# A change to a kernel

A Trainium2 kernel in raw Bass. Each change is traced through the code before it is run; then its result is given, and at the end why.

## The inputs

From the reference program:

~~~python
kernel_name = 'mk_seq_postln_d1_jaxref_r2_00dda2'
_drawn_inputs = setup_inputs
def setup_inputs(seed: int=0):
    np.random.seed(seed)
    _w = jnp.asarray
    def _L0_attn_setup():
        import jax, jax.numpy as jnp
        import numpy as np
        HEADS = 16
        NUM_LANDMARKS = 64
        PINV_ITERS = 6
        D_MODEL = 512
        def _moore_penrose_pinv(x, num_iters):
            m = x.shape[-1]
            I = jnp.eye(m, dtype=x.dtype)
            V = x
            for _ in range(num_iters):
                KV = x @ V
                V = 0.25 * V @ (13.0 * I - KV @ (15.0 * I - KV @ (7.0 * I - KV)))
            return V
        key = jax.random.key(seed)
        k1, k2, k3 = jax.random.split(key, 3)
        b, n, d = (4, 2048, D_MODEL)
        hidden_states = jax.random.normal(k1, (b, n, d), dtype=jnp.float32)
        Wqkv = jax.random.normal(k2, (d, 3 * d), dtype=jnp.float32) * 0.02
        bqkv = jnp.zeros((3 * d,), dtype=jnp.float32)
        Wout = jax.random.normal(k3, (d, d), dtype=jnp.float32) * 0.02
        bout = jnp.zeros((d,), dtype=jnp.float32)
        return {'hidden_states': hidden_states, 'Wqkv': Wqkv, 'bqkv': bqkv, 'Wout': Wout, 'bout': bout}
    _L0_attn_in = _L0_attn_setup()
    def _L0_ffn_setup():
        import jax, jax.numpy as jnp
        import numpy as np
        INT8_MAX = 127.0
        def _absmax_scale(x, axes):
            amax = jnp.max(jnp.abs(x), axis=axes, keepdims=True)
            return jnp.maximum(amax, 1e-12) / INT8_MAX
        key = jax.random.key(seed)
        k1, k2 = jax.random.split(key)
        lhs = jax.random.normal(k1, (4, 4096, 512), dtype=jnp.float32)
        rhs = jax.random.normal(k2, (512, 512), dtype=jnp.float32)
        return {'lhs': lhs, 'rhs': rhs}
    _L0_ffn_in = _L0_ffn_setup()
    _d = {'L0_attn_hidden_states': _L0_attn_in['hidden_states'], 'L0_attn_Wqkv': _L0_attn_in['Wqkv'], 'L0_attn_bqkv': _L0_attn_in['bqkv'], 'L0_attn_Wout': _L0_attn_in['Wout'], 'L0_attn_bout': _L0_attn_in['bout'], 'L0_ffn_rhs': _L0_ffn_in['rhs']}
    _x0 = _d['L0_attn_hidden_states']
    _d['L0_attn_hidden_states'] = jax.random.normal(jax.random.fold_in(jax.random.key(seed), 1), (8, 2048, 512), dtype=_x0.dtype)
    del _x0
    return _d
def setup_inputs(seed=0):
    import zlib
    import numpy as np
    out = dict(_drawn_inputs(seed))
    spreads = {'L0_attn_bqkv': (0.0, 0.1), 'L0_attn_bout': (0.0, 0.278)}
    factors = {'L0_attn_Wqkv': 6.864}
    for name, (base, spread) in spreads.items():
        noise = np.random.default_rng([zlib.crc32(name.encode()), seed]).standard_normal(out[name].shape)
        drawn = base * np.exp(spread * noise) if base else spread * noise
        out[name] = jnp.asarray(drawn.astype(out[name].dtype))
    for name, factor in factors.items():
        out[name] = (out[name] * factor).astype(out[name].dtype)
    return out
~~~

## The kernel

This version passes the check below. Parts that the changes do not touch are left out, as marked.

~~~python
from contextlib import ExitStack
import concourse.bass as bass
from concourse import mybir
F32 = mybir.dt.float32
F32R = mybir.dt.float32r
BF16 = mybir.dt.bfloat16
ALU = mybir.AluOpType
ACT = mybir.ActivationFunctionType
X = mybir.AxisListType.X
RMAX = bass.bass_isa.ReduceOp.max
P = 128
BATCH, N, D = 8, 2048, 512
HEADS, LM, DH = 16, 64, 32
ITERS = 6
KC = D // P
TILES = N // P
CH = 4
G = HEADS * DH // P
PAIRS = HEADS // 2
SEG = N // LM
# ... lines 21 to 23 left out
DUOS = N // 256
FIRST, SECOND, LAST = 0, 1, DUOS - 1
TURNS = DUOS - 3
PINV = ["KT"] + ["AT", "AN", "C", "E", "V"] * ITERS
# ... lines 28 to 76 stand in the diff
    def __init__(self, engine, sem, batch, per_batch):
        self.engine, self.sem, self.start = engine, sem, batch * per_batch
        self.n, self.loop = 0, 0
    def enter(self, per_turn):
        self.before, self.per_turn = self.n, per_turn
# ... lines 82 to 88 left out
def build(nc, x_in, wqkv, bqkv, wout, bout, rhs, out):
    ctx = ExitStack()
    with ctx:
        def sb(name, shape, dt=F32, stack=ctx):
            return stack.enter_context(nc.sbuf_tensor(name, shape, dt))
        def ps(name, cols):
            return ctx.enter_context(nc.psum_tensor(name, [P, cols], F32))
        def sem(name):
            return ctx.enter_context(nc.semaphore(name))
        XH, XL = (sb(n, [P, KC, N], F32R) for n in ("XH", "XL"))
        WQH, WQL, WKH, WKL = (sb(n, [P, KC, D], F32R) for n in ("WQH", "WQL", "WKH", "WKL"))
        WSH, WSL = (sb(n, [P, KC, D], F32R) for n in ("WSH", "WSL"))
        QRHS = sb("QRHS", [P, KC, D], BF16)
        RSC = sb("RSC", [P, D])
        BOUT = sb("BOUT", [P, D])
        IDENT = sb("IDENT", [P, P])
        EYE = sb("EYE", [P, LM])
        BIAS = sb("BIAS", [P, 3 * G])
        KLH, KLL, QLH, QLL = (sb(n, [P, G, 256], F32R) for n in ("KLH", "KLL", "QLH", "QLL"))
# ... lines 108 to 121 left out
        with ExitStack() as start:
            RAWW = sb("RAWW", [P, KC, 3 * D], F32, start)
            RAWO = sb("RAWO", [P, KC, D], F32, start)
            RAWR = sb("RAWR", [P, KC, D], F32, start)
            RAMAX = sb("RAMAX", [P, D], F32, start)
            RALL = sb("RALL", [P, D], F32, start)
            RINV = sb("RINV", [P, D], F32, start)
        with ExitStack() as phase1:
# ... lines 130 to 143 stand in the diff
            MX2 = sb("MX2", [P, PAIRS], F32, phase1)
            SM2 = sb("SM2", [P, PAIRS], F32, phase1)
        XR1 = E3[:, :].rearrange("p (s d) -> p s d", s=4)
        with ExitStack() as phase2:
            MH, ML = (sb(n, [P, PAIRS, P], F32R, phase2) for n in ("MH", "ML"))
            QH, QL = (sb(n, [P, G, 256], F32R, phase2) for n in ("QH", "QL"))
            PR = sb("PR", [P, 2, HEADS * LM], F32, phase2)
            ATH, ATL = (sb(n, [P, PAIRS, 256], F32R, phase2) for n in ("ATH", "ATL"))
            OH, OL = (sb(n, [P, G, 256], F32R, phase2) for n in ("OH", "OL"))
            XR = sb("XR", [P, 2, D], F32, phase2)
            YB = sb("YB", [P, 2, D], F32, phase2)
            X1 = sb("X1", [P, 2, D], F32, phase2)
            ZB = sb("ZB", [P, 2, D], F32, phase2)
            QT = sb("QT", [P, 2, KC, P], BF16, phase2)
        SBANK = ps("SBANK", 2048)
        WORK = [ps("WORK0", 512), ps("WORK1", 512)]
        EB = [ps("EB0", 512), ps("EB1", 512)]
        AVB, PIB = EB
# ... lines 162 to 164 left out
        o_t = out.rearrange("b (t p) d -> (b t) p d", p=P)
        raw_in, w_hi, w_lo, w_out, w_kept = (sem(n) for n in ("raw_in", "w_hi", "w_lo", "w_out", "w_kept"))
        r_max, r_all, const_done, start_done = (sem(n) for n in ("r_max", "r_all", "const_done", "start_done"))
        x_loaded = [sem(f"x_loaded{s}") for s in range(4)]
        xr_loaded = [sem(f"xr_loaded{s}") for s in range(2)]
        stored = [sem(f"stored{s}") for s in range(2)]
        w_loaded = sem("w_loaded")
        xt_ready, xt_hi, xt_lo, xs_done, xs_hi, xs_lo = (sem(n) for n in (
# ... lines 173 to 179 stand in the diff
        et_ready, et_hi, et_lo = (sem(n) for n in ("et_ready", "et_hi", "et_lo"))
        av_ready, yc_act, yc_dve, yt_ready, y_done = (sem(n) for n in (
            "av_ready", "yc_act", "yc_dve", "yt_ready", "y_done"))
        m_ready, m_zero, m_hi, m_lo = (sem(n) for n in ("m_ready", "m_zero", "m_hi", "m_lo"))
        q_ready, q_hi, q_lo = (sem(n) for n in ("q_ready", "q_hi", "q_lo"))
        b_ready, b_sub, b_exp, b_sum, b_norm = (sem(n) for n in ("b_ready", "b_sub", "b_exp", "b_sum", "b_norm"))
        c_ready, c_hi, c_lo = (sem(n) for n in ("c_ready", "c_hi", "c_lo"))
        d_ready, d_hi, d_lo = (sem(n) for n in ("d_ready", "d_hi", "d_lo"))
# ... lines 188 to 190 left out
        f_ready, z_read, z_sum, z_stat, z_rstd, o_done = (sem(n) for n in (
            "f_ready", "z_read", "z_sum", "z_stat", "z_rstd", "o_done"))
        dve_own, pool_own, rhs_own = (sem(n) for n in ("dve_own", "pool_own", "rhs_own"))
        def m_block(m, q, h):
            r = slice(64 * h, 64 * h + 64)
            at = 64 * q + 32 * h
# ... lines 197 to 208 left out
        def _(sp):
# ... lines 210 to 212 left out
            sp.dma_start(BIAS[:], bqkv.rearrange("(t p) -> p t", p=P), allow_slow_non_contiguous=True).then_inc(raw_in, 16)
            sp.dma_start(BOUT[:], bout.rearrange("(a d) -> a d", a=1).to_broadcast([P, D])).then_inc(raw_in, 16)
            for n, (dram, count) in enumerate(((wo_d, 1), (wv_d, 4))):
                sp.wait_ge(w_hi, count)
                sp.dma_start(dram[0], WSH[:].bitcast(F32)).then_inc(w_kept, 16)
                sp.wait_ge(w_lo, count)
                sp.dma_start(dram[1], WSL[:].bitcast(F32)).then_inc(w_kept, 16)
# ... lines 220 to 228 stand in the diff
                    sp.dma_start(XR1[:, t % 4, :], x_t[bass.ds(tiles_before + t, 1)].rearrange("a p d -> p (a d)")
                                 ).then_inc(x_loaded[t % 4], 16)
                sp.wait_ge(v_ready, b * (G * CH) + G * CH)
                sp.dma_start(WSH[:].bitcast(F32), wo_d[0]).then_inc(w_loaded, 16)
                sp.dma_start(WSL[:].bitcast(F32), wo_d[1]).then_inc(w_loaded, 16)
                sp.wait_ge(m_lo, b + 1)
                def load(i):
                    for s in range(2):
                        t = b * TILES + i * 2 + s
# ... lines 238 to 259 stand in the diff
        @block.gpsimd
        def _(pool):
            n = 0
            def constant(instruction):
# ... lines 264 to 346 left out
        def _(pe):
            def mm3(out_ap, lh, ll, rh, rl, start, stop):
                nc.tensor.matmul(out_ap, lh, rh, start=start, stop=False)
                nc.tensor.matmul(out_ap, lh, rl, start=False, stop=False)
                return nc.tensor.matmul(out_ap, ll, rh, start=False, stop=stop)
# ... lines 352 to 354 left out
            with pe.Fori(0, BATCH) as b:
                def work(step_):
                    last = WORK_LAST[step_]
                    if last is not None:
# ... lines 359 to 368 stand in the diff
                            pe.wait_ge(y_done, b * PAIRS + at[0] + 1)
                    return WORK[WORK_BANK[step_]]
                def queries(i, half):
                    if half == 0 and i is not FIRST:
                        pe.wait_ge(b_sub, b * TILES + i * 2 - 1)
                    for k in range(2):
                        g = 2 * half + k
                        for kc in range(KC):
                            mm = mm3(SBANK[:, half * 512 + k * 256:half * 512 + (k + 1) * 256],
                                     WQH[:, kc, g * P:(g + 1) * P], WQL[:, kc, g * P:(g + 1) * P],
# ... lines 379 to 390 stand in the diff
                        mm.then_inc(xt_ready, 1)
                    elif kind == "K":
                        _, g, c = st
                        w = work(st)
                        pe.wait_ge(xt_lo, b * TILES + 4 * c + 4)
                        for kc in range(KC):
                            ws, xs = (kc, slice(g * P, (g + 1) * P)), (kc, slice(c * 512, (c + 1) * 512))
                            mm = mm3(w[:], WKH[:, ws[0], ws[1]], WKL[:, ws[0], ws[1]], XH[:, xs[0], xs[1]],
                                     XL[:, xs[0], xs[1]], kc == 0, kc == KC - 1)
                        mm.then_inc(k_ready, 1)
                    elif kind == "V":
                        _, g, c = st
# ... lines 403 to 406 left out
                        for kc in range(KC):
                            ws, xs = (kc, slice(g * P, (g + 1) * P)), (kc, slice(c * 512, (c + 1) * 512))
                            mm = mm3(w[:], WSH[:, ws[0], ws[1]], WSL[:, ws[0], ws[1]], XH[:, xs[0], xs[1]],
                                     XL[:, xs[0], xs[1]], kc == 0, kc == KC - 1)
                        mm.then_inc(v_ready, 1)
                    elif kind == "VT":
                        _, g, c = st
                        w = work(st)
                        pe.wait_ge(v_out, b * (G * CH) + g * CH + c + 1)
                        for k in range(4):
# ... lines 417 to 431 stand in the diff
                            cols = slice((p % 2) * P, (p % 2) * P + P)
                            mm = mm3(SBANK[:, p * P:(p + 1) * P], QLH[:, p // 2, cols], QLL[:, p // 2, cols],
                                     KLH[:, p // 2, cols], KLL[:, p // 2, cols], True, True)
                        mm.then_inc(sim2_ready, 1)
                    elif kind == "S":
                        _, p, c = st
# ... lines 438 to 443 left out
                        cols, toks = slice((p % 2) * P, (p % 2) * P + P), slice(c * 512, (c + 1) * 512)
                        mm3(SBANK[:, toks], QLH[:, g, cols], QLL[:, g, cols], KTH[:, toks], KTL[:, toks],
                            True, True).then_inc(s_ready, 1)
                    elif kind == "ET":
                        _, p, c = st
                        w = work(st)
                        pe.wait_ge(s_exp, b * (PAIRS * CH) + p * CH + c + 1)
                        for k in range(4):
                            at = c * 512 + k * P
                            mm = nc.tensor.transpose(w[:, k * P:(k + 1) * P], E3[:, at:at + P], IDENT[:])
                        mm.then_inc(et_ready, 1)
                    elif kind == "AV":
                        _, p, c = st
                        if c == 0:
                            if p:
                                pe.wait_ge(yc_dve, b * PAIRS + p)
                            pe.wait_ge(vt_lo, b * (G * CH) + (p // 2 + 1) * CH)
# ... lines 461 to 470 stand in the diff
                        w = work(st)
                        pe.wait_ge(yc_dve, b * PAIRS + p + 1)
                        nc.tensor.transpose(w[:, 0:P], YS[:], IDENT[:]).then_inc(yt_ready, 1)
                    elif kind == "PINV":
                        _, k, what = st
# ... lines 476 to 482 left out
                        for p in range(PAIRS):
                            for h in range(2):
                                r = slice(64 * h, 64 * h + 64)
                                mm = nc.tensor.matmul(PIB[r, p * LM:(p + 1) * LM], left[r, p, :],
                                                      EYE[r, :] if right is None else right[r, p, :],
# ... lines 488 to 495 stand in the diff
                        settle_pe()
                        for p in range(PAIRS):
                            for h in range(2):
                                r = slice(64 * h, 64 * h + 64)
# ... lines 500 to 506 stand in the diff
                            pe.wait_ge(q_lo, (b * DUOS + i) * 4 + 4)
                        elif mid:
                            pe.wait_ge(c_lo, (b * DUOS + i - 1) * 4 + 2)
                        for g in range(G):
                            q = (g, slice(s * P, (s + 1) * P))
                            mm = mm3(SBANK[:, s * 1024 + g * 256:s * 1024 + (g + 1) * 256], QH[:, q[0], q[1]],
                                     QL[:, q[0], q[1]], KLH[:, g, :], KLL[:, g, :], True, True)
                        mm.then_inc(b_ready, 1)
                    def turn(s):
# ... lines 516 to 519 left out
                        for c in range(KC):
                            mm = nc.tensor.transpose(w[:, c * P:(c + 1) * P], YB[:, s, c * P:(c + 1) * P], IDENT[:])
                        mm.then_inc(ft_ready, 1)
                    def ffn(s):
                        pe.wait_ge(qt_done, b * TILES + (i - 2) * 2 + s + 1)
                        for c in range(KC):
                            mm = nc.tensor.matmul(EB[s][:], QT[:, s, c, :], QRHS[:, c, :], start=c == 0, stop=c == KC - 1)
                        mm.then_inc(f_ready, 1)
# ... lines 528 to 533 stand in the diff
                        for k in range(2):
                            g = 2 * half + k
                            for q in range(2):
                                p = 2 * g + q
                                mm = mm3(w[:, k * 256:(k + 1) * 256], MH[:, p, :], ML[:, p, :], ATH[:, p, :],
                                         ATL[:, p, :], q == 0, q == 1)
                        mm.then_inc(d_ready, 1)
                    def project(s):
# ... lines 542 to 546 left out
                        for g in range(G):
                            mm = mm3(EB[s][:], OH[:, g, s * P:(s + 1) * P], OL[:, g, s * P:(s + 1) * P],
# ... lines 549 to 593 left out
        def _(act):
            act.wait_ge(raw_in, 80)
            nc.scalar.copy(WSH[:], RAWO[:]).then_inc(w_hi, 1)
            nc.scalar.copy(WQH[:], RAWW[:, :, 0:D]).then_inc(w_hi, 1)
            nc.scalar.copy(WKH[:], RAWW[:, :, D:2 * D]).then_inc(w_hi, 1)
            act.wait_ge(w_kept, 32)
            nc.scalar.copy(WSH[:], RAWW[:, :, 2 * D:3 * D]).then_inc(w_hi, 1)
# ... lines 601 to 609 stand in the diff
                        act.wait_ge(b_ready, b * TILES + i * 2)
                    for k in range(2):
                        g = 2 * half + k
                        nc.scalar.activation(QH[:, g, :], SBANK[:, half * 512 + k * 256:half * 512 + (k + 1) * 256],
                                             ACT.Identity, bias=BIAS[:, g:g + 1]).then_inc(q_hi, 1)
                for st in STEPS:
                    kind = st[0]
                    w = WORK[WORK_BANK[st]] if st in WORK_BANK else None
# ... lines 618 to 625 stand in the diff
                        nc.scalar.activation(KTH[:, c * 512:(c + 1) * 512], w[:], ACT.Identity,
                                             bias=BIAS[:, G + g:G + g + 1]).then_inc(k_hi, 1)
                    elif kind == "V":
                        _, g, c = st
                        n = g * CH + c
                        act.wait_ge(v_ready, b * (G * CH) + n + 1)
                        act.wait_ge(vt_ready, b * (G * CH) + n)
                        nc.scalar.activation(VST[:], w[:], ACT.Identity,
                                             bias=BIAS[:, 2 * G + g:2 * G + g + 1]).then_inc(v_out, 1)
                    elif kind == "VT":
                        _, g, c = st
                        act.wait_ge(vt_ready, b * (G * CH) + g * CH + c + 1)
# ... lines 638 to 650 stand in the diff
                                nc.scalar.copy(hi[r, :, i * LM:(i + 1) * LM], LMS[r, q * G:(q + 1) * G, :]
                                               ).then_inc(lm_hi, 1)
                    elif kind == "SIM2":
                        act.wait_ge(sim2_sub, b + 1)
                        nc.scalar.activation(KN[:], KN[:], ACT.Exp, scale=SCALE).then_inc(sim2_exp, 1)
                    elif kind == "PINV" and st[2] in ("KT", "AT", "V"):
                        _, k, what = st
# ... lines 658 to 661 left out
                    elif kind == "EXP":
                        _, p, c = st
# ... lines 664 to 669 left out
                    elif kind == "ET":
                        _, p, c = st
# ... lines 672 to 677 left out
                    elif kind == "YC":
                        p = st[1]
                        act.wait_ge(av_ready, b * (PAIRS * CH) + (p + 1) * CH)
                        if p:
# ... lines 682 to 689 stand in the diff
                        for q in range(2):
                            for h in range(2):
                                dst, src = m_block(MH, q, h)
                                nc.scalar.copy(dst, src).then_inc(m_hi, 1)
                def step(i, new, mid, old):
# ... lines 695 to 699 left out
                    def exps(s):
                        act.wait_ge(b_sub, b * TILES + i * 2 + s + 1)
                        nc.scalar.activation(PR[:, s, :], PR[:, s, :], ACT.Exp, scale=SCALE).then_inc(b_exp, 1)
                    def attended(half):
                        act.wait_ge(d_ready, (b * DUOS + i - 1) * 2 + half + 1)
                        act.wait_ge(e_ready, b * TILES + (i - 1) * 2)
                        nc.scalar.copy(OH[:, 2 * half:2 * half + 2, :], WORK[half][:].rearrange("p (k m) -> p k m", k=2)
                                       ).then_inc(d_hi, 1)
                    def second_norm(s):
# ... lines 709 to 714 stand in the diff
                        if old:
                            act.wait_ge(z_sum, t - 1)
                        nc.scalar.activation(X1[:, s, :], YB[:, s, :], ACT.Identity, bias=NMR[:, s:s + 1],
                                             scale=RSTD[:, s:s + 1]).then_inc(x1_done, 1)
# ... lines 719 to 737 left out
                    if new and i is not LAST:
                        queries(i + 1, 0)
                    if old:
                        second_norm(0)
# ... lines 742 to 747 stand in the diff
                        queries(i + 1, 1)
                    if new:
                        turned(0, 0)
                        turned(0, 1)
                    if mid:
# ... lines 753 to 764 left out
        def _(dve):
            sub = ALU.subtract
# ... lines 767 to 777 left out
            for c in range(KC):
                first(nc.vector.tensor_tensor(RAWR[:, c, :], RAWR[:, c, :], RINV[:], ALU.mult))
            first(nc.vector.tensor_scalar(RAWR[:], RAWR[:], MAGIC, None, ALU.add))
            nc.vector.tensor_scalar(QRHS[:], RAWR[:], -MAGIC, None, ALU.add).then_inc(start_done, 1)
            dve.wait_ge(const_done, CONSTANTS)
            dve.wait_ge(w_kept, 64)
# ... lines 784 to 792 stand in the diff
                        g = 2 * half + k
                        nc.vector.scalar_tensor_tensor(QL[:, g, :], SBANK[:, half * 512 + k * 256:half * 512 + (k + 1) * 256],
                                                       BIAS[:, g:g + 1], QH[:, g, :].bitcast(F32), ALU.add, sub
                                                       ).then_inc(q_lo, 1)
                for st in STEPS:
                    kind = st[0]
                    bank = WORK_BANK.get(st)
# ... lines 800 to 811 stand in the diff
                        dve.wait_ge(k_hi, b * (G * CH) + g * CH + c + 1)
                        nc.vector.scalar_tensor_tensor(KTL[:, toks], w[:], BIAS[:, G + g:G + g + 1],
                                                       KTH[:, toks].bitcast(F32), ALU.add, sub).then_inc(k_lo, 1)
                    elif kind == "VT":
                        _, g, c = st
# ... lines 817 to 825 stand in the diff
                                dve.wait_ge(lm_hi, b * 8 + 4 * q + i + 1)
                                nc.vector.tensor_tensor(lo[r, :, i * LM:(i + 1) * LM], LMS[r, q * G:(q + 1) * G, :],
# ... lines 828 to 833 stand in the diff
                                   [:, :, 64 * h:64 * h + 64]) for h in range(2)]
                        for r, sims2 in blocks:
                            link(nc.vector.tensor_reduce(MX2[r, :], sims2, X, ALU.max))
                        for r, sims2 in blocks:
                            ins = nc.vector.tensor_tensor(KN[r], sims2, spread(MX2[r, :], 64, PAIRS, LM), sub)
# ... lines 839 to 842 left out
                        nc.vector.tensor_tensor(KN[:], KN[:], spread(SM2[:], P, PAIRS, LM), ALU.mult).then_inc(kn_done, 1)
                    elif kind == "PINV" and st[2] in ("AN", "C", "E"):
                        _, k, what = st
                        dve.wait_ge(pinv_ready, b * len(PINV) + k + 1)
                        out_, times = {"AN": (T1, 7.0), "C": (T2, 15.0), "E": (T1, 13.0)}[what]
# ... lines 848 to 857 stand in the diff
                        _, p, c = st
                        dve.wait_ge(et_hi, b * (PAIRS * CH) + p * CH + c + 1)
                        nc.vector.tensor_tensor(ETB[:, c % 2, :, P:2 * P], w[:].rearrange("p (k m) -> p k m", k=4),
                                                ETB[:, c % 2, :, 0:P].bitcast(F32), sub).then_inc(et_lo, 1)
                    elif kind == "YC":
# ... lines 863 to 865 left out
                    elif kind == "YT":
                        p = st[1]
                        dve.wait_ge(s_exp, b * (PAIRS * CH) + (p + 1) * CH)
                        link(nc.vector.tensor_reduce(R3S[:, p:p + 1], R3[:, p, :], X, ALU.add))
                        link(nc.vector.reciprocal(R3S[:, p:p + 1], R3S[:, p:p + 1]))
                        dve.wait_ge(yt_ready, b * PAIRS + p + 1)
                        for h in range(2):
                            r, at = slice(64 * h, 64 * h + 64), 64 * (p % 2) + 32 * h
# ... lines 874 to 881 stand in the diff
                                dve.wait_ge(m_hi, b * 4 + 4)
                                dst, src = m_block(ML, q, h)
                                ins = nc.vector.tensor_tensor(dst, src, m_block(MH, q, h)[0].bitcast(F32), sub)
                        ins.then_inc(m_lo, 1)
                def step(i, new, mid, old):
                    def shift(s):
                        t = b * TILES + i * 2 + s
                        sims = SBANK[:, s * 1024:(s + 1) * 1024].rearrange("p (h m) -> p h m", m=LM)
# ... lines 890 to 999 left out
~~~

## The check

Each version is built for the chip and then run in the instruction-level simulator with its race detector on. The run must end, and the outputs must be finite and agree with the reference within bounds. A version can fail by a data race, a semaphore race, a deadlock, NaN or inf, wrong values, a read of memory that it has not written, or a refusal by the build. The simulator fills memory that was never written with NaN and refuses most reads of bytes that still belong to an earlier tile.

## Change 1, to the kernel above

~~~diff
--- before.py
+++ after.py
@@ -28,49 +28,48 @@
 PINV_ACT = [sum(w in ("KT", "AT", "V") for w in PINV[:k]) for k in range(len(PINV) + 1)]
 PINV_DVE = [k - a for k, a in enumerate(PINV_ACT)]
 def phase1_steps():
-    steps = [("XT", t) for t in range(4)]
-    for c in range(1, CH):
-        steps += [("K", 0, c - 1), ("XT", 4 * c), ("V", 0, c - 1), ("XT", 4 * c + 1), ("XT", 4 * c + 2),
-                  ("VT", 0, c - 1), ("XT", 4 * c + 3)]
-    steps += [("LM",), ("K", 0, CH - 1), ("V", 0, CH - 1), ("SIM2",), ("VT", 0, CH - 1)]
-    steps += [("S", 0, c) for c in range(CH)] + [("MAX", 0)]
     pinv = list(enumerate(PINV))
     def inverse():
         return [("PINV", *pinv.pop(0))] if pinv else []
-    steps += [("EXP", 0, c) for c in range(CH)] + inverse()
+    steps = [("XT", t) for t in range(4)]
+    for c in range(1, CH):
+        steps += [("K", 0, c - 1)] + [("XT", 4 * c + k) for k in range(4)]
+    steps += [("V", 0, 0), ("LM",), ("K", 0, CH - 1), ("VT", 0, 0), ("LMT",)]
+    steps += [("V", 0, 1), ("VT", 0, 1), ("SIM2",)]
+    for c in range(CH):
+        steps += [("S", 0, c), ("M", 0, c)]
+    steps += [("V", 0, 2), ("MAX", 0)] + inverse() + [("EXP", 0, c) for c in range(CH)] + [("VT", 0, 2)]
     for p in range(PAIRS):
         g, more = p // 2, p + 1 < PAIRS
-        if p % 2 and g + 1 < G:
-            steps += [("K", g + 1, c) for c in range(CH)]
-        if more:
-            steps += [("S", p + 1, c) for c in range(CH)]
-        steps += [("ET", p, 0)]
-        if p:
-            steps += [("YT", p - 1)]
-        if more:
-            steps += [("MAX", p + 1)]
+        yt = [("YT", p - 1)] if p else []
+        sims = [[("S", p + 1, c), ("M", p + 1, c)] if more else [] for c in range(CH)]
+        top = [("MAX", p + 1)] if more else []
+        exps = [("EXP", p + 1, c) for c in range(CH)] if more else []
+        if p % 2:
+            if more:
+                fill = [[("K", g + 1, c)] for c in range(CH)]
+            else:
+                fill = [[("Q", 0)], [], [("Q", 1)], []]
+            steps += [("ET", p, 0)] + fill[0] + [("ET", p, 1)] + yt + fill[1] + [("AV", p, 0), ("ET", p, 2)]
+            steps += fill[2] + inverse() + [("AV", p, 1), ("ET", p, 3)] + fill[3] + inverse()
+            steps += [("AV", p, 2)] + sims[0] + sims[1] + inverse() + sims[2] + sims[3] + [("AV", p, 3), ("YC", p)]
+            if more:
+                steps += [("V", g + 1, 0)] + top + inverse() + [("VT", g + 1, 0)] + exps
+        else:
+            v, vt = ([[(kind, g, c)] if ("V", g, c) not in steps else [] for c in range(CH)] for kind in ("V", "VT"))
+            steps += [("ET", p, 0)] + v[1] + inverse() + [("ET", p, 1)] + vt[1] + yt + [("AV", p, 0)] + sims[0] + sims[1]
+            steps += v[2] + [("ET", p, 2)] + inverse() + sims[2] + sims[3] + vt[2] + [("AV", p, 1)] + v[3]
+            steps += [("ET", p, 3)] + top + inverse() + vt[3] + [("AV", p, 2)] + inverse() + exps
+            steps += [("AV", p, 3), ("YC", p)]
+    while pinv:
         steps += inverse()
-        for c in range(CH):
-            if c + 1 < CH:
-                steps += [("ET", p, c + 1)]
-            if more:
-                steps += [("EXP", p + 1, c)]
-            steps += [("AV", p, c)]
-            if c + 1 < CH:
-                steps += inverse()
-        steps += [("YC", p)]
-        if p % 2 and g + 1 < G:
-            steps += [("V", g + 1, 0)]
-            for c in range(CH):
-                steps += [("V", g + 1, c + 1)] if c + 1 < CH else []
-                steps += [("VT", g + 1, c)]
-    assert not pinv
-    return steps + [("Q",), ("YT", PAIRS - 1), ("MFIN",)]
+    assert len(set(steps)) == len(steps)
+    return steps + [("YT", PAIRS - 1), ("MFIN",)]
 STEPS = phase1_steps()
-RING = [s for s in STEPS if s[0] in ("XT", "K", "V", "VT", "LM", "ET", "YT")]
+RING = [s for s in STEPS if s[0] in ("K", "V", "VT", "ET", "YT")]
 WORK_BANK = {s: n % 2 for n, s in enumerate(RING)}
 WORK_LAST = {s: RING[n - 2] if n >= 2 else None for n, s in enumerate(RING)}
-DVE_BATCH, DVE_LOOP = 124, 12
+DVE_BATCH, DVE_LOOP = 132, 12
 POOL_BATCH, POOL_LOOP = 96, 12
 CONSTANTS = 14
 class Chain:
@@ -130,14 +129,15 @@
             KTH, KTL = (sb(n, [P, N], F32R, phase1) for n in ("KTH", "KTL"))
             VH, VL = (sb(n, [P, TILES, P], F32R, phase1) for n in ("VH", "VL"))
             E3 = sb("E3", [P, N], F32, phase1)
+            VST = sb("VST", [P, D], F32, phase1)
+            XS = sb("XS", [P, KC, LM], F32, phase1)
+            XSB = sb("XSB", [P, KC, 2 * LM], F32R, phase1)
+            LMS = sb("LMS", [P, 2 * G, LM], F32, phase1)
+            YS = sb("YS", [P, P], F32, phase1)
             ETB = sb("ETB", [P, 2, 4, 2 * P], F32R, phase1)
             KN, VTI, ATI, T1, T2 = (sb(n, [P, PAIRS, LM], F32, phase1) for n in ("KN", "VTI", "ATI", "T1", "T2"))
-            VST = sb("VST", [P, D], F32, phase1)
-            XS = sb("XS", [P, KC, LM], F32, phase1)
-            XSH, XSL = (sb(n, [P, KC, LM], F32R, phase1) for n in ("XSH", "XSL"))
-            LMS = sb("LMS", [P, 2 * G, LM], F32, phase1)
-            YS = sb("YS", [P, P], F32, phase1)
             Y = sb("Y", [P, PAIRS, DH], F32, phase1)
+            MC = sb("MC", [P, CH], F32, phase1)
             NM3 = sb("NM3", [P, PAIRS], F32, phase1)
             R3 = sb("R3", [P, PAIRS, CH], F32, phase1)
             R3S = sb("R3S", [P, PAIRS], F32, phase1)
@@ -173,7 +173,8 @@
             "xt_ready", "xt_hi", "xt_lo", "xs_done", "xs_hi", "xs_lo"))
         k_ready, k_hi, k_lo = (sem(n) for n in ("k_ready", "k_hi", "k_lo"))
         v_ready, v_out, vt_ready, vt_hi, vt_lo = (sem(n) for n in ("v_ready", "v_out", "vt_ready", "vt_hi", "vt_lo"))
-        lm_ready, lm_out, lm_hi, lm_lo = (sem(n) for n in ("lm_ready", "lm_out", "lm_hi", "lm_lo"))
+        lm_ready, lm_copied, lmt_ready, lm_out, lm_sum, lm_hi, lm_lo = (sem(n) for n in (
+            "lm_ready", "lm_copied", "lmt_ready", "lm_out", "lm_sum", "lm_hi", "lm_lo"))
         sim2_ready, sim2_sub, sim2_exp, kn_done = (sem(n) for n in ("sim2_ready", "sim2_sub", "sim2_exp", "kn_done"))
         pinv_ready, pinv_act, pinv_dve = (sem(n) for n in ("pinv_ready", "pinv_act", "pinv_dve"))
         s_ready, s_max, s_exp = (sem(n) for n in ("s_ready", "s_max", "s_exp"))
@@ -220,9 +221,8 @@
             sp.wait_ge(w_kept, 64)
             sp.wait_ge(start_done, 1)
             with sp.Fori(0, BATCH) as b:
-                tiles_before, stores_before = sp.snap(b * TILES), sp.snap(b * (16 * DUOS))
-                for s in range(2):
-                    sp.wait_ge(stored[s], stores_before)
+                tiles_before, attends_before = sp.snap(b * TILES), sp.snap(b * (DUOS * 2))
+                sp.wait_ge(d_ready, attends_before)
                 for t in range(TILES):
                     if t >= 4:
                         sp.wait_ge(xt_ready, tiles_before + (t - 3))
@@ -238,22 +238,13 @@
                         sp.wait_ge(y_read, b * TILES + (i * 2 + s - 1 if not isinstance(i, int) or i else 0))
                         sp.dma_start(XR[:, s, :], x_t[bass.ds(t, 1)].rearrange("a p d -> p (a d)")
                                      ).then_inc(xr_loaded[s], 16)
-                def store(i):
-                    for s in range(2):
-                        t = sp.snap(b * TILES + i * 2 + s)
-                        sp.wait_ge(o_done, t + 1)
-                        sp.dma_start(o_t[bass.ds(t, 1)].rearrange("a p d -> p (a d)"), ZB[:, s, :]
-                                     ).then_inc(stored[s], 16)
                 load(0)
                 load(1)
                 with sp.Fori(0, DUOS - 2) as j:
                     load(j + 2)
-                    store(j)
                 sp.wait_ge(e_ready, b * TILES + TILES)
                 sp.dma_start(WSH[:].bitcast(F32), wv_d[0]).then_inc(w_loaded, 16)
                 sp.dma_start(WSL[:].bitcast(F32), wv_d[1]).then_inc(w_loaded, 16)
-                store(DUOS - 2)
-                store(DUOS - 1)
             for s in range(2):
                 sp.wait_ge(stored[s], BATCH * DUOS * 16)
             sp.wait_ge(w_loaded, BATCH * 64)
@@ -359,10 +350,6 @@
                         kind, *at = last
                         if kind in ("K", "V", "VT"):
                             pe.wait_ge({"K": k_lo, "V": v_out, "VT": vt_lo}[kind], b * (G * CH) + at[0] * CH + at[1] + 1)
-                        elif kind == "XT":
-                            pe.wait_ge(xs_done, b * TILES + at[0] + 1)
-                        elif kind == "LM":
-                            pe.wait_ge(lm_out, (b + 1) * (2 * G))
                         elif kind == "ET":
                             pe.wait_ge(et_lo, b * (PAIRS * CH) + at[0] * CH + at[1] + 1)
                         else:
@@ -379,12 +366,13 @@
                                      XH[:, kc, bass.ds(i * 256, 256)], XL[:, kc, bass.ds(i * 256, 256)],
                                      kc == 0, kc == KC - 1)
                     mm.then_inc(q_ready, 1)
-                pe.wait_ge(o_done, b * TILES)
                 for st in STEPS:
                     kind = st[0]
                     if kind == "XT":
                         t = st[1]
-                        w = work(st)
+                        w = SBANK[:, (t % 4) * 512:(t % 4 + 1) * 512]
+                        if t >= 4:
+                            pe.wait_ge(xs_done, b * TILES + t - 3)
                         pe.wait_ge(x_loaded[t % 4], b * (16 * CH) + 16 * (t // 4 + 1))
                         for c in range(KC):
                             mm = nc.tensor.transpose(w[:, c * P:(c + 1) * P], XR1[:, t % 4, c * P:(c + 1) * P], IDENT[:])
@@ -417,15 +405,20 @@
                             mm = nc.tensor.transpose(w[:, k * P:(k + 1) * P], VST[:, k * P:(k + 1) * P], IDENT[:])
                         mm.then_inc(vt_ready, 1)
                     elif kind == "LM":
-                        w = work(st)
                         pe.wait_ge(xs_lo, b + 1)
+                        for q, (wh, wl) in enumerate(((WQH, WQL), (WKH, WKL))):
+                            for kc in range(KC):
+                                for w in (wh, wl):
+                                    mm = nc.tensor.matmul(SBANK[:, q * 512:(q + 1) * 512], XSB[:, kc, :], w[:, kc, :],
+                                                          start=kc == 0 and w is wh, stop=kc == KC - 1 and w is wl)
+                        mm.then_inc(lm_ready, 1)
+                    elif kind == "LMT":
+                        pe.wait_ge(lm_copied, (b + 1) * 2)
                         for m in range(2 * G):
-                            wh, wl = (WQH, WQL) if m < G else (WKH, WKL)
-                            cols = slice((m % G) * P, (m % G + 1) * P)
-                            for kc in range(KC):
-                                mm = mm3(w[:, m * LM:(m + 1) * LM], wh[:, kc, cols], wl[:, kc, cols],
-                                         XSH[:, kc, :], XSL[:, kc, :], kc == 0, kc == KC - 1)
-                        mm.then_inc(lm_ready, 1)
+                            src = (T1, T2)[m // G][:].rearrange("p a m -> p (a m)")
+                            mm = nc.tensor.transpose(SBANK[:, 1024 + m * P:1024 + (m + 1) * P],
+                                                     src[:, (m % G) * P:(m % G + 1) * P], IDENT[:])
+                        mm.then_inc(lmt_ready, 1)
                     elif kind == "SIM2":
                         pe.wait_ge(lm_lo, b * 8 + 8)
                         for p in range(PAIRS):
@@ -461,10 +454,9 @@
                         pe.wait_ge(et_lo, b * (PAIRS * CH) + p * CH + c + 1)
                         for k in range(4):
                             t = 4 * c + k
-                            nc.tensor.matmul(AVB[:, 0:2 * P], VH[:, t, :], ETB[:, c % 2, k, :], start=t == 0,
-                                             stop=False, skip_group_check=True)
-                            mm = nc.tensor.matmul(AVB[:, 0:P], VL[:, t, :], ETB[:, c % 2, k, 0:P], start=False,
-                                                  stop=t == TILES - 1, skip_group_check=True)
+                            nc.tensor.matmul(AVB[:, 0:2 * P], VH[:, t, :], ETB[:, c % 2, k, :], start=t == 0, stop=False)
+                            mm = nc.tensor.matmul(AVB[:, 0:2 * P], VL[:, t, :], ETB[:, c % 2, k, :], start=False,
+                                                  stop=t == TILES - 1)
                         mm.then_inc(av_ready, 1)
                     elif kind == "YT":
                         p = st[1]
@@ -488,8 +480,9 @@
                                                       start=True, stop=True)
                         mm.then_inc(pinv_ready, 1)
                     elif kind == "Q":
-                        queries(FIRST, 0)
-                        queries(FIRST, 1)
+                        if st[1] == 0:
+                            pe.wait_ge(s_exp, (b + 1) * (PAIRS * CH))
+                        queries(FIRST, st[1])
                     elif kind == "MFIN":
                         pe.wait_ge(pinv_act, b * PINV_ACT[-1] + PINV_ACT[-1])
                         pe.wait_ge(y_done, b * PAIRS + PAIRS)
@@ -500,7 +493,6 @@
                                 mm = nc.tensor.matmul(PIB[r, p * DH:(p + 1) * DH], VTI[r, p, :], Y[r, p, :],
                                                       start=True, stop=True)
                         mm.then_inc(m_ready, 1)
-                pe.wait_ge(m_lo, b + 1)
                 def step(i, new, mid, old):
                     def sims(s):
                         if s == 0:
@@ -528,6 +520,8 @@
                     def attend(half):
                         w = WORK[half]
                         if half == 0:
+                            if i is SECOND:
+                                pe.wait_ge(m_lo, b + 1)
                             pe.wait_ge(c_lo, (b * DUOS + i) * 4)
                         if half and old:
                             pe.wait_ge(qt_done, b * TILES + (i - 1) * 2)
@@ -601,9 +595,6 @@
             act.wait_ge(const_done, CONSTANTS)
             act.wait_ge(start_done, 1)
             with act.Fori(0, BATCH) as b:
-                act.wait_ge(o_done, b * TILES)
-                for s in range(2):
-                    act.wait_ge(stored[s], b * (16 * DUOS))
                 def queries(i, half):
                     act.wait_ge(q_ready, (b * DUOS + i) * 2 + half + 1)
                     if half == 0 and i is not FIRST:
@@ -618,8 +609,12 @@
                     if kind == "XT":
                         t = st[1]
                         act.wait_ge(xt_ready, b * TILES + t + 1)
-                        nc.scalar.copy(XH[:, :, t * P:(t + 1) * P], w[:].rearrange("p (c k) -> p c k", c=KC)
+                        nc.scalar.copy(XH[:, :, t * P:(t + 1) * P],
+                                       SBANK[:, (t % 4) * 512:(t % 4 + 1) * 512].rearrange("p (c k) -> p c k", c=KC)
                                        ).then_inc(xt_hi, 1)
+                        if t == TILES - 1:
+                            act.wait_ge(xs_done, (b + 1) * TILES)
+                            nc.scalar.copy(XSB[:, :, 0:LM], XS[:]).then_inc(xs_hi, 1)
                     elif kind == "K":
                         _, g, c = st
                         act.wait_ge(k_ready, b * (G * CH) + g * CH + c + 1)
@@ -638,13 +633,18 @@
                         nc.scalar.copy(VH[:, 4 * c:4 * c + 4, :], w[:].rearrange("p (k d) -> p k d", k=4)
                                        ).then_inc(vt_hi, 1)
                     elif kind == "LM":
-                        act.wait_ge(xs_done, (b + 1) * TILES)
-                        nc.scalar.copy(XSH[:], XS[:]).then_inc(xs_hi, 1)
+                        for s in range(2):
+                            act.wait_ge(stored[s], b * (16 * DUOS))
                         act.wait_ge(lm_ready, b + 1)
+                        for q, dst in enumerate((T1, T2)):
+                            nc.scalar.copy(dst[:], SBANK[:, q * 512:(q + 1) * 512].rearrange("p (a m) -> p a m", m=LM)
+                                           ).then_inc(lm_copied, 1)
+                    elif kind == "LMT":
+                        act.wait_ge(lmt_ready, b + 1)
                         for m in range(2 * G):
-                            nc.scalar.activation(LMS[:, m, :], w[:, m * LM:(m + 1) * LM], ACT.Identity,
+                            nc.scalar.activation(LMS[:, m, :], SBANK[:, 1024 + m * P:1024 + m * P + LM], ACT.Identity,
                                                  bias=BIAS[:, m:m + 1], scale=1.0 / SEG).then_inc(lm_out, 1)
-                        act.wait_ge(lm_out, (b + 1) * (2 * G))
+                        act.wait_ge(lm_sum, b + 1)
                         for q, hi in enumerate((QLH, KLH)):
                             for i in range(4):
                                 r = slice(32 * i, 32 * i + 32)
@@ -682,8 +682,7 @@
                             act.wait_ge(yt_ready, b * PAIRS + p)
                         nc.scalar.copy(YS[:], AVB[:, 0:P]).then_inc(yc_act, 1)
                     elif kind == "Q":
-                        queries(FIRST, 0)
-                        queries(FIRST, 1)
+                        queries(FIRST, st[1])
                     elif kind == "MFIN":
                         act.wait_ge(m_ready, b + 1)
                         act.wait_ge(m_zero, b + 1)
@@ -709,6 +708,11 @@
                         act.wait_ge(z_rstd, b * TILES + (i - 2) * 2 + s + 1)
                         nc.scalar.activation(ZB[:, s, :], ZB[:, s, :], ACT.Identity, bias=NMR[:, 2 + s:3 + s],
                                              scale=RSTD[:, 2 + s:3 + s]).then_inc(o_done, 1)
+                    def store(s):
+                        t = b * TILES + (i - 2) * 2 + s
+                        act.wait_ge(o_done, t + 1)
+                        nc.scalar.dma_start(o_t[bass.ds(t, 1)].rearrange("a p d -> p (a d)"), ZB[:, s, :]
+                                            ).then_inc(stored[s], 16)
                     def first_norm(s):
                         t = b * TILES + (i - 1) * 2 + s
                         act.wait_ge(y_rstd, t + 1)
@@ -742,6 +746,10 @@
                         second_norm(1)
                     if mid:
                         first_norm(0)
+                    if old:
+                        store(0)
+                        store(1)
+                    if mid:
                         first_norm(1)
                         rounded(0)
                     if new and i is not LAST:
@@ -784,9 +792,6 @@
             dve.wait_ge(start_done, 1)
             with dve.Fori(0, BATCH) as b:
                 link = Chain(dve, dve_own, b, DVE_BATCH)
-                dve.wait_ge(o_done, b * TILES)
-                for s in range(2):
-                    dve.wait_ge(stored[s], b * (16 * DUOS))
                 def queries(i, half):
                     dve.wait_ge(q_hi, (b * DUOS + i) * 4 + 2 * half + 2)
                     for k in range(2):
@@ -800,12 +805,17 @@
                     w = WORK[bank] if bank is not None else None
                     if kind == "XT":
                         t = st[1]
+                        w = SBANK[:, (t % 4) * 512:(t % 4 + 1) * 512]
                         dve.wait_ge(xt_hi, b * TILES + t + 1)
-                        nc.vector.tensor_tensor(XL[:, :, t * P:(t + 1) * P], w[:].rearrange("p (c k) -> p c k", c=KC),
+                        nc.vector.tensor_tensor(XL[:, :, t * P:(t + 1) * P], w.rearrange("p (c k) -> p c k", c=KC),
                                                 XH[:, :, t * P:(t + 1) * P].bitcast(F32), sub).then_inc(xt_lo, 1)
                         nc.vector.tensor_reduce(XS[:, :, t * 4:(t + 1) * 4],
-                                                w[:].rearrange("p (c s j) -> p c s j", c=KC, j=SEG), X, ALU.add
+                                                w.rearrange("p (c s j) -> p c s j", c=KC, j=SEG), X, ALU.add
                                                 ).then_inc(xs_done, 1)
+                        if t == TILES - 1:
+                            dve.wait_ge(xs_hi, b + 1)
+                            nc.vector.tensor_tensor(XSB[:, :, LM:2 * LM], XS[:], XSB[:, :, 0:LM].bitcast(F32), sub
+                                                    ).then_inc(xs_lo, 1)
                     elif kind == "K":
                         _, g, c = st
                         toks = slice(c * 512, (c + 1) * 512)
@@ -817,9 +827,10 @@
                         dve.wait_ge(vt_hi, b * (G * CH) + g * CH + c + 1)
                         nc.vector.tensor_tensor(VL[:, 4 * c:4 * c + 4, :], w[:].rearrange("p (k d) -> p k d", k=4),
                                                 VH[:, 4 * c:4 * c + 4, :].bitcast(F32), sub).then_inc(vt_lo, 1)
-                    elif kind == "LM":
-                        dve.wait_ge(xs_hi, b + 1)
-                        nc.vector.tensor_tensor(XSL[:], XS[:], XSH[:].bitcast(F32), sub).then_inc(xs_lo, 1)
+                    elif kind == "LMT":
+                        dve.wait_ge(lm_out, (b + 1) * (2 * G))
+                        nc.vector.scalar_tensor_tensor(LMS[:], SBANK[:, 1024:2048].rearrange("p (m k) -> p m k", k=P)[:, :, LM:P],
+                                                       1.0 / SEG, LMS[:], ALU.mult, ALU.add).then_inc(lm_sum, 1)
                         for q, (lo, hi) in enumerate(((QLL, QLH), (KLL, KLH))):
                             for i in range(4):
                                 r = slice(32 * i, 32 * i + 32)
@@ -828,6 +839,8 @@
                                                         hi[r, :, i * LM:(i + 1) * LM].bitcast(F32), sub
                                                         ).then_inc(lm_lo, 1)
                     elif kind == "SIM2":
+                        for s in range(2):
+                            dve.wait_ge(stored[s], b * (16 * DUOS))
                         dve.wait_ge(sim2_ready, b + 1)
                         blocks = [(slice(64 * h, 64 * h + 64),
                                    SBANK[64 * h:64 * h + 64, 0:PAIRS * P].rearrange("p (q m) -> p q m", q=PAIRS)
@@ -848,10 +861,15 @@
                         nc.vector.scalar_tensor_tensor(out_[:], EYE[:].rearrange("p (a m) -> p a m", a=1).to_broadcast([P, PAIRS, LM]),
                                                        times, PIB[:].rearrange("p (q m) -> p q m", q=PAIRS),
                                                        ALU.mult, sub).then_inc(pinv_dve, 1)
+                    elif kind == "M":
+                        _, p, c = st
+                        dve.wait_ge(s_ready, b * (PAIRS * CH) + p * CH + c + 1)
+                        top = nc.vector.tensor_reduce(MC[:, c:c + 1], SBANK[:, c * 512:(c + 1) * 512], X, ALU.max)
+                        if c == CH - 1:
+                            link(top)
                     elif kind == "MAX":
                         p = st[1]
-                        dve.wait_ge(s_ready, b * (PAIRS * CH) + (p + 1) * CH)
-                        link(nc.vector.tensor_reduce(NM3[:, p:p + 1], SBANK[:], X, ALU.max))
+                        link(nc.vector.tensor_reduce(NM3[:, p:p + 1], MC[:], X, ALU.max))
                         nc.vector.tensor_scalar(NM3[:, p:p + 1], NM3[:, p:p + 1], -SCALE, None, ALU.mult
                                                 ).then_inc(s_max, 1)
                     elif kind == "ET":
@@ -874,8 +892,7 @@
                             ins = nc.vector.tensor_scalar(Y[r, p, :], w[r, at:at + DH], R3S[r, p:p + 1], None, ALU.mult)
                         ins.then_inc(y_done, 1)
                     elif kind == "Q":
-                        queries(FIRST, 0)
-                        queries(FIRST, 1)
+                        queries(FIRST, st[1])
                     elif kind == "MFIN":
                         for q in range(2):
                             for h in range(2):
~~~

### Trace

1. The hunks, in the diff's order.
 - `phase1_steps` is rewritten: V/VT chunks are spread through the pair loop, kinds M and LMT are new, and Q carries a half. RING loses XT and LM. DVE_BATCH goes from 124 to 132.
 - Phase 1 buffers are reordered: VST, XS, a joint XSB [P,KC,128], LMS and YS now precede ETB, and MC is added.
 - Semaphores lm_copied, lmt_ready and lm_sum are new.
 - SP: the batch start waits on `d_ready` instead of `stored`, and the stores leave SP.
 - PE: XT uses SBANK bank t%4; LM is row-form into banks 0 and 1; LMT transposes into banks 2 and 3; AV's second matmul covers 256 columns; Q is per half; the m_lo wait moves into `attend`.
 - ACT: batch-start waits go, the XSB high copy moves to the last XT, LM copies to T1/T2, LMT fills LMS, and stores are issued here.
 - DVE: batch-start waits go, XT reads SBANK, XSB low moves, and LMT sum, M per bank and MAX over MC are added.

2. XT banks. XT t writes columns (t%4)*512, one bank. For t=4 it waits `xs_done >= b*16+1`, the reduce of tile 0; for t=15 it waits 12, the reduce of tile 11. DVE reads the bank twice and xs_done comes second; ACT's copy precedes through xt_hi. Bank reuse closes.

3. LM. `pe.wait_ge(xs_lo, b + 1)`: xs_lo follows xs_hi, which follows `xs_done (b+1)*TILES`, so all four banks have been read. lhsT is XSB[:, kc, :], 128 columns (64 high, 64 low); rhs is 512 wide. The output is [128,512], one bank each for Q and K. `start` is true only for kc=0 with wh, `stop` only for kc=3 with wl. Shapes close. The columns of XSB are written 0:64 by ACT and 64:128 by DVE before the read.

4. LMT. ACT copies two banks into T1 and T2, so lm_copied gains 2 per batch and PE waits for (b+1)*2. Eight transposes of [128,128] fill columns 1024 to 2047. Each gives head features on partitions, with high sums in columns 0:64 and low sums in 64:128. ACT writes high/32 + bias (8 increments of lm_out), DVE adds low/32, then lm_sum releases ACT. The arithmetic agrees with the former mm3. SIM2 then writes banks 0 and 1 after `lm_lo b*8+8`. This holds.

5. Do phase 1 writes hit phase 2 data now that the batch-start waits are gone? By KiB per partition, phase 2 has MH/ML 0–8, QH/QL 8–16, PR 16–24, ATH/ATL 24–40, OH/OL 40–48, XR 48–52, YB 52–56, X1 56–60, ZB 60–64, QT 64–66. Phase 1 has KTH/KTL 0–16, VH/VL 16–32, E3 32–40, VST 40–42, XS 42–43, XSB 43–45, LMS 45–47, YS 47–47.5, ETB 47.5–55.5, KN 55.5–57.5, VTI to 59.5, ATI to 61.5, T1 to 63.5, T2 to 65.5. The E3 loads overlay ATL; SP waits for all attends through d_ready. XS, XSB and LMS overlay OH/OL, read by projections that PE issued before XT; the Trainium skill's TensorE page states that matmuls complete in program order. T1/T2 overlay ZB and QT; ACT waits on both `stored` semaphores in LM first, and DVE does so before KN in SIM2. The overlays close.

6. The AV accumulation. The second matmul now adds VL times ETB's 256 columns onto the bank. It starts only at t=0 with the VH matmul over the same 256 columns, so every column has been written first in the group. The extra low-by-low term is small, and closes.

7. The step order for p=0, unrolled. Before the pair loop: `("V", 0, 0)`, LM, K(0,3), VT(0,0), LMT, V(0,1), VT(0,1), SIM2, the S/M steps, V(0,2), MAX, one PINV, four EXPs, VT(0,2). So chunks 0, 1 and 2 of group 0 are issued. In the loop p=0 is even, so the comprehension gives empty v[1], v[2], vt[1], vt[2], because those V steps are already in `steps`, and v[3]=[V(0,3)], vt[3]=[VT(0,3)].

8. The p=0 sequence is then ET(0,0), PINV, ET(0,1), AV(0,0), S(1,0), M, S(1,1), M, ET(0,2), PINV, S(1,2), M, S(1,3), M, AV(0,1), V(0,3), ET(0,3), MAX(1), PINV, VT(0,3), AV(0,2), and so on. VT(0,3) stands after AV(0,0) in PE's single stream.

9. What does AV(0,0) wait for? The unchanged lines read `if c == 0:` then `pe.wait_ge(vt_lo, b * (G * CH) + (p // 2 + 1) * CH)`. For b=0, p=0 this is vt_lo >= 4. DVE increments vt_lo once per VT step, and each waits on vt_hi, which ACT raises only after `vt_ready` from PE's VT. With VT(0,0), (0,1) and (0,2) done, vt_lo is 3. The fourth needs PE's VT(0,3), behind the blocked AV(0,0).

10. Could the hunk have altered that wait? The AV hunk begins at the `et_lo` wait, old line 461; the vt_lo line lies directly before it and is printed outside any hunk. No other engine increments vt_lo in the printed lines. In the old order, all four VT(0,c) steps came before S(0,0), and VT(g+1,0..3) before the next pair's AV, so the whole-group count was met there.

11. The same shape recurs at p=2: V(1,0) and VT(1,0) come early, AV(2,0) waits for 8, and VT(1,2) and VT(1,3) lie later. The first stop is already p=0 of batch 0. While PE is stopped, DVE can reach only M(1,0), which needs s_ready 5 from S(1,0) behind AV(0,0); ACT and SP stall in turn.

12. The remaining places, briefly. `store` sits on ACT with `o_done >= t+1` after both second norms; M links only its last reduce, and the in-between reduces write separate columns of MC. Neither comes ahead of step 9. No printed line puts a race, a bad operand or a NaN before AV(0,0).

13. Forecast: PE blocks at AV(0,0) in the first batch with vt_lo at 3 against a wait of 4, on every schedule, because the only producer of the fourth increment stands later on the same queue. The overlay changes and the LM rewrite appear sound, so a hang is the first failure expected.

Verdict before the run: it deadlocks (chance of passing: 3 in 100).

### Result

The version deadlocked.

~~~text
DeadlockException: Deadlock detected!
simulate(): machine quiescent with 9 timeline(s) still parked — deadlock:
  Core 0: PE waits for DVE, DVE waits for PE.
  The program has branches, so an instruction said to be still to come may never run.
  Core 0: PE is stuck at I-1051 (EventSemaphore, just before kernel.py:457): vt_lo (Sem131) is 3 and must be >= 4. DVE I-4730 (TensorTensor, kernel.py:828) adds 1 on each pass of its loop, and DVE is stuck in that loop at I-4833; 15 more instructions would add to it.
  Core 0: DVE is stuck at I-4833 (TensorReduce, kernel.py:867): s_ready (Sem146) is 4 and must be >= 5. PE I-951 (Matmult, kernel.py:342) adds 1 on each pass of its loop, and PE is stuck in that loop at I-1051; 31 more instructions would add to it.
  Core 0: ACT is stuck at I-3808 (EventSemaphore, just before kernel.py:676): et_ready (Sem149) is 2 and must be >= 3. PE I-1020 (Matmult, kernel.py:446) adds 1 on each pass of its loop, and PE is stuck in that loop at I-1051; 31 more instructions would add to it.
  Core 0: PL is stuck at I-290 (TensorTensor, kernel.py:205): s_ready (Sem146) is 4 and must be >= 32. PE I-951 (Matmult, kernel.py:342) adds 1 on each pass of its loop, and PE is stuck in that loop at I-1051; 31 more instructions would add to it.
  Core 0: SP is stuck at I-200 (DMAC
~~~

## Trying a fix

Step 9 found it: PE holds `vt_lo` 3 against 4 before `AV(0,0)`, ahead of `VT(0,3)`; DVE's `s_ready` 4 against 5 follows. The message is cut at SP. Each AV should wait for its own chunk; moving VT earlier would undo the new order.

~~~diff
--- before.py
+++ after.py
@@ -451,5 +451,5 @@
                             if p:
                                 pe.wait_ge(yc_dve, b * PAIRS + p)
-                            pe.wait_ge(vt_lo, b * (G * CH) + (p // 2 + 1) * CH)
+                        pe.wait_ge(vt_lo, b * (G * CH) + (p // 2) * CH + c + 1)
                         pe.wait_ge(et_lo, b * (PAIRS * CH) + p * CH + c + 1)
                         for k in range(4):
~~~

`AV(p,c)` reads only tiles 4c to 4c+3 of VH and VL, and `VT(p // 2, c)` stands before it for every pair; `vt_lo` also follows `vt_hi`. Odd pairs find their counts met, and the next group's VT follows their last AV. The main risk is a fault hidden by the hang: the left-out waits of S, EXP and ET in the new order, the moved stores, or the unguarded overlays from the second batch on. Chance of passing: 77 in 100.

The patched version passed the check.

The run confirms that the per-chunk wait removes the hang and that no second fault stops the simulator; the patched version was not run on a chip. The patch cures the fault, adds no order and gives up no part of the change. The forecast's "unguarded overlays" is false: the new `sp.wait_ge(d_ready, attends_before)` and the moved waits on `stored` guard overlays. The printed lines show no other place to mend, and no hunk was tested alone.

## Why change 1 failed

The rule comes from the code: a wait must not ask for an increment that can only follow a step standing later on the same in-order queue. In the kernel before change 1, all four VT of a group stood before that group's first AV, so the whole-group count was always reachable there.

A chip would hang too (not run): the debugging-hangs page of the Trainium skill lists unsatisfiable semaphore waits as a cause.

The trace in hindsight. The forecast of the trace was right, and steps 7 to 9 decided it. The message confirms step 9 for batch 0; what step 10 says of the old order and of the hunk rests on the printed code. Step 12 is false where it says that neither `store` nor M comes ahead of step 9: the `("M", 0, c)` steps stand before `AV(0,0)`, and DVE had passed them when it stopped at `M(1,0)`. Step 4 is inexact where it says that the arithmetic agrees with the former `mm3`: LM now also multiplies the low half of XSB by WQL and WKL, a low-by-low term that `mm3` leaves out. The stall at p=2 in step 11 was not run, since PE stopped earlier; the code gives a count of 6 there (`VT(1,0)` and `VT(1,1)` done) against the wait of 8. The closings of steps 2 to 6 were not tested beyond the stall by the failing run. The patched version leaves those lines unchanged and passes the simulator, which settles nothing about the chip.

To carry over. When a change moves producer steps later in a shared step list, recompute every wait that counts their increments, also the waits that the change does not touch: for the first group and for a later one, count the increments that can arrive without any step that stands after the wait on its own queue.
